# A change to a kernel

A Trainium2 kernel in raw Bass. Each change is traced through the code before it is run; then its result is given, and at the end why.

## The inputs

From the reference program:

~~~python
kernel_name = 'mk_sandwich_d1_jaxref_r4_401f01'
_drawn_inputs = setup_inputs
def setup_inputs(seed: int=0):
    np.random.seed(seed)
    _w = jnp.asarray
    def _L0_attn_setup():
        import jax, jax.numpy as jnp
        import numpy as np
        EMBED_DIM = 256
        NUM_HEADS = 16
        HEAD_DIM = EMBED_DIM // NUM_HEADS
        BATCH = 2
        SEQ = 512
        key = jax.random.key(seed)
        ks = jax.random.split(key, 9)
        f16 = jnp.float16
        def w(k):
            return (jax.random.normal(k, (EMBED_DIM, EMBED_DIM), dtype=jnp.float32) * 0.02).astype(f16)
        def b(k):
            return (jax.random.normal(k, (EMBED_DIM,), dtype=jnp.float32) * 0.02).astype(f16)
        hidden = (jax.random.normal(ks[0], (BATCH, SEQ, EMBED_DIM), dtype=jnp.float32) * 0.5).astype(f16)
        return {'hidden_states': hidden, 'wq': w(ks[1]), 'bq': b(ks[2]), 'wk': w(ks[3]), 'bk': b(ks[4]), 'wv': w(ks[5]), 'bv': b(ks[6]), 'wo': w(ks[7]), 'bo': b(ks[8])}
    _L0_attn_in = _L0_attn_setup()
    def _L0_ffn_setup():
        import jax, jax.numpy as jnp
        import numpy as np
        D, F, E, K = (256, 688, 8, 2)
        key = jax.random.key(seed)
        k0, k1, k2, k3, k4 = jax.random.split(key, 5)
        s = 0.02
        x = jax.random.normal(k0, (2, 128, D), jnp.float32)
        Ws = jax.random.normal(k1, (D, E), jnp.float32) * s
        bs = jnp.zeros((E,), jnp.float32)
        Wg = jax.random.normal(k2, (E, D, F), jnp.float32) * s
        Wu = jax.random.normal(k3, (E, D, F), jnp.float32) * s
        Wd = jax.random.normal(k4, (E, F, D), jnp.float32) * s
        return {'x': x, 'Ws': Ws, 'bs': bs, 'Wg': Wg, 'Wu': Wu, 'Wd': Wd}
    _L0_ffn_in = _L0_ffn_setup()
    _d = {'L0_attn_hidden_states': _L0_attn_in['hidden_states'], 'L0_attn_wq': _L0_attn_in['wq'], 'L0_attn_bq': _L0_attn_in['bq'], 'L0_attn_wk': _L0_attn_in['wk'], 'L0_attn_bk': _L0_attn_in['bk'], 'L0_attn_wv': _L0_attn_in['wv'], 'L0_attn_bv': _L0_attn_in['bv'], 'L0_attn_wo': _L0_attn_in['wo'], 'L0_attn_bo': _L0_attn_in['bo'], 'L0_ffn_Ws': _L0_ffn_in['Ws'], 'L0_ffn_bs': _L0_ffn_in['bs'], 'L0_ffn_Wg': _L0_ffn_in['Wg'], 'L0_ffn_Wu': _L0_ffn_in['Wu'], 'L0_ffn_Wd': _L0_ffn_in['Wd']}
    _x0 = _d['L0_attn_hidden_states']
    _d['L0_attn_hidden_states'] = jax.random.normal(jax.random.fold_in(jax.random.key(seed), 1), (8, 512, 256), dtype=_x0.dtype)
    del _x0
    return _d
def setup_inputs(seed=0):
    import zlib
    import numpy as np
    out = dict(_drawn_inputs(seed))
    spreads = {'L0_ffn_bs': (0.0, 0.1)}
    factors = {}
    for name, (base, spread) in spreads.items():
        noise = np.random.default_rng([zlib.crc32(name.encode()), seed]).standard_normal(out[name].shape)
        drawn = base * np.exp(spread * noise) if base else spread * noise
        out[name] = jnp.asarray(drawn.astype(out[name].dtype))
    for name, factor in factors.items():
        out[name] = (out[name] * factor).astype(out[name].dtype)
    return out
~~~

## The kernel

This version passes the check below. Parts that the changes do not touch are left out, as marked.

~~~python
from contextlib import ExitStack
import concourse.bass as bass
from concourse import mybir
ALU = mybir.AluOpType
ACT = mybir.ActivationFunctionType
AX = mybir.AxisListType
F32 = mybir.dt.float32
F16 = mybir.dt.float16
BF16 = mybir.dt.bfloat16
U32 = mybir.dt.uint32
P = 128
B, T, D = 8, 512, 256
H, HD = 16, 16
KD = D // P
QT = T // P
G, J = 4, 4
NT = B * QT
E, F = 8, 688
FC = -(-F // P)
FR = F - (FC - 1) * P
TILES_OF = ((0,), (1, 3), (2,))
FILLS = [(j, tiles) for tiles in TILES_OF for j in range(J)]
S_FILLS = [((j + J // 2) % J, tiles) for tiles in ((2, 0), (1,), (3,)) for j in range(J)]
CUTS = len(TILES_OF)
NF = len(FILLS)
def width(key_tiles):
    return sum(T - P * kt for kt in key_tiles)
P_COL = {(kt, j): sum(width(tiles) for _, tiles in FILLS[:i]) + width(tiles[:m])
         for i, (j, tiles) in enumerate(FILLS) for m, kt in enumerate(tiles)}
P_COLS = sum(width(tiles) for _, tiles in FILLS)
TOP = 2
TS = 2 * P
REGION = B * T + TS
TILES = (TOP * B * T + E * (TS - 1)) // TS
SPARE_TILES = TILES - TOP * B * T // TS
ROWS = E * REGION + (SPARE_TILES + 1) * TS
RESULTS = TOP * B * T + (E + SPARE_TILES + 1) * TS
W = D + 4
GU_UP = (FC - 1) * P
GU_LAST = 2 * GU_UP
GU = GU_LAST + P // 2 + FR
PV_LAG = 7
LN_EPS = 1e-5
LN_EPS16 = 2.0 ** -24 * 168
WSCALE = 256.0
HSCALE = 64.0
MASK = -10000.0
INV_SCALE = float(HD) ** 0.5
def hold(eng, sem, value, spare):
    eng.wait_ge(sem, value)
    eng.sem_inc(spare, 1)
class Chain:
    def __init__(self, eng, sem, spare):
        self.eng, self.sem, self.spare, self.base, self.n = eng, sem, spare, 0, 0
    def link(self, ins):
        ins.then_inc(self.sem, 1)
        self.n += 1
        hold(self.eng, self.sem, self.base + self.n, self.spare)
    def mark(self, ins):
        ins.then_inc(self.sem, 1)
        self.n += 1
    def settle(self):
        hold(self.eng, self.sem, self.base + self.n, self.spare)
    def rebase(self, base):
        self.base, self.n = base, 0
def build(nc, x, wq, wk, wv, wo, bq, bk, bv, bo, ws, bs, wg, wu, wd, out):
    x1_dram = nc.dram_tensor("x1_rows", [NT * P, D], F16).ap()
    xs_dram = nc.dram_tensor("dispatch_rows", [ROWS, W // 2], F32).ap()
    ys_dram = nc.dram_tensor("expert_rows", [RESULTS, D], F32).ap()
    outer = ExitStack()
    with outer:
        def sb(stack, name, shape, dt):
            return stack.enter_context(nc.sbuf_tensor(name, shape, dt))
        def sem(name):
            return outer.enter_context(nc.semaphore(name))
        spare = sem("spare")
        bank = [outer.enter_context(nc.psum_tensor(f"bank{i}", [P, 512], F32)) for i in range(8)]
        keep = {
            "ident": sb(outer, "ident", [P, P], F16),
            "gu": [sb(outer, f"gu_part{i}", [P, E * KD * GU], F16) for i in range(2)],
            "wd": [sb(outer, f"wd_part{i}", [P, E * FC * D], F16) for i in range(2)],
# ... lines 82 to 94 left out
def scatter_rows(gp, keep, xs_dram, part, parts):
    n = TOP * QT
    for i in range(part * n // parts, (part + 1) * n // parts):
        t, r = i // TOP, i % TOP
        gp.indirect_dma_start(
            out=xs_dram[:, :], in_=keep["rows"][:, t, r, :], in_offset=None,
            out_offset=bass.IndirectOffsetOnAxis(ap=keep["slot"][:, t, r:r + 1], axis=0),
        ).then_inc(keep["scattered"], 16)
def attention(nc, sb, sem, spare, bank, keep, x, wq, wk, wv, wo, bq, bk, bv, bo, ws, bs, wg, wu, wd,
              x1_dram, xs_dram):
    x_v = x.rearrange("b (t p) d -> b p t d", p=P)
    x1_v = x1_dram.rearrange("(b t p) d -> b p t d", t=QT, p=P)
    ident = keep["ident"]
    stack = ExitStack()
    with stack:
        wq_sb = sb(stack, "wq_sb", [P, KD, G, P], F16)
        wk_sb = sb(stack, "wk_sb", [P, KD, G, P], F16)
        wv_sb = sb(stack, "wv_sb", [P, KD, D], F16)
        wo_sb = sb(stack, "wo_sb", [P, KD, D], F16)
        bq16 = sb(stack, "bq16", [P, G], F16)
        bk16 = sb(stack, "bk16", [P, G], F16)
# ... lines 116 to 124 left out
        before = sb(stack, "before", [P, P], F16)
# ... lines 126 to 156 left out
        both = sb(stack, "both", [P, QT, E], F16)
# ... lines 158 to 168 left out
        S_BANK, ST_BANK = (bank[0], bank[1]), (bank[2], bank[3])
        PV_BANK, Q_BANK, K_BANK, M_BANK = bank[4], bank[5], bank[6], bank[7]
        M16 = M_BANK[:, :].bitcast(F16)
        spares = pT[:, 0:(SPARE_TILES + 1) * (TS // P) * W].rearrange("p (e t w) -> p e t w", t=TS // P, w=W)
        OUT = PV_BANK[:, :].rearrange("p (t j c) -> p t j c", t=QT, j=J)
        LOGITS = K_BANK[:, 0:QT * E].rearrange("p (t e) -> p t e", t=QT)
        RANKS = K_BANK[:, 64:64 + QT * E].rearrange("p (t e) -> p t e", t=QT)
        TOTAL = K_BANK[:, 128:128 + E]
# ... lines 177 to 179 left out
        pool_const = sem("pool_const")
        const_ready = sem("const_ready")
        zero_ready = sem("zero_ready")
        bias_ready = sem("bias_ready")
        var_ready = sem("var_ready")
        veps_ready = sem("veps_ready")
        std_ready = sem("std_ready")
        cen_ready = sem("cen_ready")
        rstd_ready = sem("rstd_ready")
        xn_ready = sem("xn_ready")
        v_out = sem("v_out")
        q_filled, q_taken = sem("q_filled"), sem("q_taken")
        k_filled, k_taken = sem("k_filled"), sem("k_taken")
        m_filled, m_taken = sem("m_filled"), sem("m_taken")
        s_mm = sem("s_mm")
        s_max = sem("s_max")
        st_mm = sem("st_mm")
        p_ready = sem("p_ready")
        pv_mm = sem("pv_mm")
        att_out = sem("att_out")
        x1_ready = sem("x1_ready")
        xn2_ready = sem("xn2_ready")
        x1_out = sem("x1_out")
        both_ready = sem("both_ready")
        dif_ready = sem("dif_ready")
        e1_ready = sem("e1_ready")
        slot_ready = sem("slot_ready")
        cut_ready = sem("cut_ready")
        ids_ready = sem("ids_ready")
        spare_ready = sem("spare_ready")
        copy_ready = sem("copy_ready")
        zeros_out = sem("zeros_out")
        dve_chain = sem("dve_chain")
        ws_chain = sem("ws_chain")
        y16_ready = sem("y16_ready")
        piece_in = [sem(f"piece_in{j}") for j in range(2)]
        hi_ready = sem("hi_ready")
        scaled_ready = sem("scaled_ready")
        lo_ready = sem("lo_ready")
        LAST = G * B - 1
        AT_Q, AT_K, AT_V, AT_MAXIMA = (1, 2), (3, 4), 5, (6, 7)
        AT_ATT_T, AT_NEXT_T, AT_Y, AT_XN2_T = ((0, 7), (0, 8)), ((0, 10), (0, 11)), ((1, 0), (1, 2)), (2, 11)
        AT_LOGITS, AT_RANKS = (3, 1), (3, 8)
        VALUES_AT = {8: (0, 1), 9: (2, 3), 10: (4, 5), 11: (6,)}
        LATE_AT = {0: (7,), 2: (8, 9), 3: (10, 11)}
        AT_TAKE_ATT, AT_TAKE_V = 4, 7
        AT_NEXT_NORM = ((0, 0), (0, 1), (0, 1), (0, 2), (0, 3), (0, 5), (0, 6))
        AT_FINISH = ((1, 1), (1, 3), (1, 4), (1, 5), (1, 6), (1, 7), (1, 8), (1, 9),
                     (2, 0), (2, 1), (2, 2), (2, 3), (2, 4), (2, 5), (2, 6), (2, 7), (2, 8), (2, 9))
        AT_ROUTE = ((3, 2), (3, 3), (3, 3), (3, 4), (3, 5), (3, 6))
        AT_SLOTS = ((3, 9), (3, 10), (3, 11), (3, 11))
        AT_SCATTER = ((0, 1), (0, 2), (1, 0), (1, 2))
        def uses_of():
            q, k, m = [], [], [("xnT", 0)]
            for g in range(G - 1):
                q.append(("q", g))
                k.append(("k", g))
                m.append(("v", g))
            q.append(("max", 0))
            for b in range(B + 1):
                for g in range(G):
                    grp, chain = G * b + g, b > 0
                    project = grp + 3 <= LAST
                    if chain and g == 1:
                        k.append(("y0", b - 1))
                        m.append(("y1", b - 1))
                    if chain and g == 3:
                        k.append(("logits", b - 1))
                    if project:
                        q.append(("q", grp + 3))
                        k.append(("k", grp + 3))
                        m.append(("v", grp + 3))
                    if grp + 1 <= LAST:
                        q.append(("max", grp + 1))
                    if chain and g == 0:
                        m.append(("attT", b - 1))
                    if g == 0 and b < B - 1:
                        m.append(("xnT", b + 1))
                    if chain and g == 2:
                        m.append(("xn2T", b - 1))
                    if chain and g == 3:
                        k.append(("ranks", b - 1))
            return {key: n for bank_uses in (q, k, m) for n, key in enumerate(bank_uses)}
        USE = uses_of()
        PIECES = 3 * E
        EARLY = 6
        PIECES_AT = {(b, g): tuple(range(EARLY + 2 * (G * b + g), min(EARLY + 2 * (G * b + g) + 2, PIECES)))
                     for b in range(B) for g in range(G)}
        def stage_of(n):
            which = n % 3
            if which == 1:
                return stage[n % 2][:, :]
            return stage[n % 2][:, 0:KD * F]
        def landed(n):
            return sum(16 * (2 if m % 3 == 1 else 1) for m in range(n % 2, n + 1, 2))
        def places(n, part):
            e, which = n // 3, n % 3
            if which == 1:
                return ((keep["wd"][part][:, e * (FC * D):(e + 1) * (FC * D)], stage_of(n)),)
            dst = keep["gu"][part][:, e * (KD * GU):(e + 1) * (KD * GU)].rearrange("p (k c) -> p k c", k=KD)
            src = stage_of(n).rearrange("p (k f) -> p k f", k=KD)
            at, last_at = (0, GU_LAST) if which == 0 else (GU_UP, GU_LAST + P // 2)
            return ((dst[:, :, at:at + GU_UP], src[:, :, 0:GU_UP]),
                    (dst[:, :, last_at:last_at + FR], src[:, :, GU_UP:F]))
        with nc.Block() as block:
            @block.sync
            def _(sp):
                def load_x(dst, b, signal):
                    sp.dma_start(dst[:, :, :], x_v[b, :, :, :]).then_inc(signal, 16)
                def load_piece(n):
# ... lines 290 to 292 left out
                    if which == 1:
# ... lines 294 to 296 left out
                        sp.dma_start(st[0:FR, (FC - 1) * D:FC * D], wd[e, (FC - 1) * P:F, :]).then_inc(signal, 16)
                    else:
                        sp.dma_start(stage_of(n).rearrange("p (k f) -> p k f", k=KD),
                                     (wg, None, wu)[which][e, :, :].rearrange("(k p) f -> p k f", p=P)
                                     ).then_inc(signal, 16)
                def batch(b):
                    first = EARLY + 2 + 2 * G * b
                    def pieces(lo, hi):
                        for n in range(first + lo, min(first + hi, PIECES)):
                            load_piece(n)
                    pieces(0, 2)
                    if b < B - 2:
                        sp.wait_ge(xn_ready, b + 2)
                        load_x(x_sb, b + 2, x_in)
                    pieces(2, 4)
                    if b:
                        sp.wait_ge(x1_ready, b)
                        sp.dma_start(x1_v[b - 1, :, :, :], x1[:, :, :]).then_inc(x1_out, 16)
                    load_x(xr_sb, b, xr_in)
                    pieces(4, 2 * G)
                sp.sem_inc(x1_out, 16)
                load_x(x_sb, 0, x_in)
                for dst, src in ((wq_sb[:, :, :, :], wq), (wk_sb[:, :, :, :], wk), (wv_sb[:, :, :], wv),
                                 (wo_sb[:, :, :], wo), (bq16[:, :], bq), (bk16[:, :], bk),
                                 (bv_sb[:, :], bv.partition_broadcast(P)),
                                 (bo_sb[:, :], bo.partition_broadcast(P)),
# ... lines 323 to 342 left out
            def _(pool):
# ... lines 344 to 347 left out
                ch.link(gp.memset(ones[:, :], 1.0))
                any_f = dict(allow_small_or_imprecise_dtypes=True)
                ch.link(gp.iota(spare_ids[:, :, :], [[TS, SPARE_TILES + 1], [1, TS // P]],
                                base=TOP * B * T + E * TS, channel_multiplier=TS // P, **any_f))
                ch.link(gp.iota(ids[:, :, :], [[TOP * P, QT], [1, TOP]], base=0, channel_multiplier=TOP, **any_f))
                pool.sem_inc(ids_ready, 1)
                ch.link(gp.iota(iota8[:, :], [[1, E]], base=0, channel_multiplier=0,
                                allow_small_or_imprecise_dtypes=True))
                ch.link(gp.iota(keep["fill"][:, :], [[REGION, E]], base=0, channel_multiplier=0,
                                allow_small_or_imprecise_dtypes=True))
                ch.link(gp.iota(keep["first"][:, :], [[REGION, E]], base=0, channel_multiplier=0,
                                allow_small_or_imprecise_dtypes=True))
                for part in keep["gu"]:
                    ch.link(gp.memset(part[:, :].rearrange("p (r c) -> p r c", c=GU)[:, :, GU_LAST + FR:GU_LAST + P // 2],
                                      0.0))
                ch.link(gp.memset(ident[:, :], 0.0))
                ch.link(gp.affine_select(out=ident[:, :], in_=ident[:, :], compare_op=ALU.not_equal, fill=1.0,
                                         base=0, pattern=[[-1, P]], channel_multiplier=1))
                ch.link(gp.memset(before[:, :], 0.0))
# ... lines 367 to 377 left out
                def rsqrt(n):
                    pool.wait_ge(var_ready, n + 1)
                    gp.tensor_scalar(veps[:, :], mv[:, :, 1], LN_EPS16, None, ALU.add).then_inc(veps_ready, 1)
                    pool.wait_ge(veps_ready, n + 1)
                    gp.tensor_tensor(std[:, :], veps[:, :], power[:, 0, :], ALU.pow).then_inc(std_ready, 1)
                    pool.wait_ge(std_ready, n + 1)
                    gp.tensor_tensor(rstd[:, :], std[:, :], power[:, 1, :], ALU.pow).then_inc(rstd_ready, 1)
                def low_part(n):
                    pool.wait_ge(scaled_ready, n + 1)
                    for (dst, src), (high, _) in zip(places(n, 1), places(n, 0)):
                        last = gp.tensor_tensor(dst, src, high, ALU.subtract)
                    last.then_inc(lo_ready, 1)
                def cut(grp, c):
                    pool.wait_ge(p_ready, NF * grp + J * (c + 1) + 2)
                    tiles = TILES_OF[c]
                    at = P_COL[tiles[0], 0]
                    banks = pT[:, at:at + J * width(tiles)].rearrange("p (j n) -> p j n", j=J)
                    for kt in tiles:
                        at = P_COL[kt, 0] - P_COL[tiles[0], 0]
                        diagonal = banks[:, :, at:at + P]
                        last = gp.affine_select(out=diagonal, in_=diagonal, compare_op=ALU.is_ge, fill=0.0, base=0,
                                                pattern=[[0, J], [1, P]], channel_multiplier=-1)
                    last.then_inc(cut_ready, 1)
                def batch(b):
                    first, in_last, scattering = b == 0, b == B - 1, b >= 2
                    for g in range(G):
                        for c in range(CUTS):
                            at = (g, c)
                            if at == (0, 0) and not in_last:
                                rsqrt(1 if first else 3 * b - 1)
                            cut(G * b + g, c)
                            if at == (1, 1) and not first:
                                rsqrt(3 * b - (1 if in_last else 0))
                            if at == (2, 0) and not first:
                                rsqrt(3 * b + 1 - (1 if in_last else 0))
                            if c < len(PIECES_AT[b, g]):
                                low_part(PIECES_AT[b, g][c])
                            if at in AT_SCATTER and scattering:
                                if at == AT_SCATTER[0]:
                                    pool.wait_ge(slot_ready, b - 1)
                                    pool.wait_ge(copy_ready, b - 1)
                                scatter_rows(gp, keep, xs_dram, AT_SCATTER.index(at), len(AT_SCATTER))
# ... lines 420 to 430 left out
            def _(act):
# ... lines 432 to 437 left out
                def take_xnT(b):
                    act.wait_ge(m_filled, USE["xnT", b] + 1)
                    sc.activation(xnT[:, :, :], m16, ACT.Copy).then_inc(m_taken, 1)
                def take_q(grp):
                    act.wait_ge(q_filled, USE["q", grp] + 1)
                    sc.activation(qT[:, grp % G, :], Q_BANK[:, :], ACT.Identity, bias=bq_sb[:, grp % G:grp % G + 1]
                                  ).then_inc(q_taken, 1)
                def take_k(grp):
                    act.wait_ge(k_filled, USE["k", grp] + 1)
                    sc.activation(kT[:, grp % G, :], K_BANK[:, :], ACT.Identity, bias=bk_sb[:, grp % G:grp % G + 1]
                                  ).then_inc(k_taken, 1)
                def take_q_max(grp):
                    act.wait_ge(q_filled, USE["max", grp] + 1)
                    sc.activation(qT[:, grp % G, :], Q_BANK[:, :], ACT.Copy).then_inc(q_taken, 1)
                def high_part(n):
                    act.wait_ge(piece_in[n % 2], landed(n))
                    for dst, src in places(n, 0):
                        last = sc.activation(dst, src, ACT.Copy, scale=WSCALE)
                    last.then_inc(hi_ready, 1)
                def scale_stage(n):
                    act.wait_ge(hi_ready, n + 1)
                    sc.activation(stage_of(n), stage_of(n), ACT.Copy, scale=WSCALE).then_inc(scaled_ready, 1)
                def take_attT(b):
                    act.wait_ge(m_filled, USE["attT", b] + 1)
                    sc.activation(attT[:, :, :], m16, ACT.Copy).then_inc(m_taken, 1)
                def take_xn2T(b):
                    act.wait_ge(m_filled, USE["xn2T", b] + 1)
                    sc.activation(attT[:, :, :], m16, ACT.Copy).then_inc(m_taken, 1)
                def copy_rows(b):
                    act.wait_ge(xn2_ready, b + 1)
                    sc.activation(rows16[:, :, 1, 0:D], xn2, ACT.Copy).then_inc(copy_ready, 1)
                def weight(b):
                    act.wait_ge(dif_ready, b + 1)
                    sc.activation(e1[:, :], dif[:, :], ACT.Exp).then_inc(e1_ready, 1)
                def batch(b, first, in_last):
                    for g in range(G):
                        grp = G * b + g
                        for i, (j, tiles) in enumerate(FILLS):
                            lo, hi = P_COL[tiles[0], j], P_COL[tiles[0], j] + width(tiles)
                            act.wait_ge(st_mm, NF * grp + i + 1)
                            act.wait_ge(pv_mm, NF * grp + i + 1)
                            sc.activation(pT[:, lo:hi], ST_BANK[i % 2][:, 0:hi - lo], ACT.Exp,
                                          scale=1.0 / INV_SCALE).then_inc(p_ready, 1)
                            if i == AT_Q[1] + 1 and grp + 3 <= LAST:
                                take_q(grp + 3)
                            if i == AT_K[1] + 1 and grp + 3 <= LAST:
                                take_k(grp + 3)
                            if i == AT_MAXIMA[1] + 1 and grp < LAST:
                                take_q_max(grp + 1)
                            if (g, i) == (0, 9) and not first:
                                take_attT(b - 1)
                            if (g, i) == (0, 11) and not in_last:
                                take_xnT(b + 1)
                            if (g, i) == (3, 0) and not first:
                                take_xn2T(b - 1)
                            if (g, i) == (3, 2) and not first:
                                copy_rows(b - 1)
                            if (g, i) == (3, 5) and not first:
                                weight(b - 1)
                            if i in (3, 7) and i // 4 < len(PIECES_AT[b, g]):
                                high_part(PIECES_AT[b, g][i // 4])
                            if i in (4, 8) and i // 4 <= len(PIECES_AT[b, g]):
                                scale_stage(PIECES_AT[b, g][i // 4 - 1])
# ... lines 501 to 519 left out
            def _(dve):
# ... lines 521 to 531 left out
                HALVES = (range(QT // 2), range(QT // 2, QT))
                def norm_stats(src, half):
                    for t in HALVES[half]:
                        last = v.bn_stats(stats[:, t, :], src[:, t, :])
                    if half:
                        ch.mark(last)
                def norm_moments(n):
                    ch.settle()
                    for t in range(QT):
                        last = v.bn_aggr(mv[:, t, :], stats[:, t, :])
                    last.then_inc(var_ready, 1)
                def norm_centre(src, n, half):
                    if half == 0:
                        dve.wait_ge(var_ready, n + 1)
                    for t in HALVES[half]:
                        last = v.tensor_scalar(cen[:, t, :], src[:, t, :], mv[:, t, 0:1], None, ALU.subtract)
                    if half:
                        last.then_inc(cen_ready, 1)
                def norm_scale(dst, n, half):
                    if half == 0:
                        dve.wait_ge(cen_ready, n + 1)
                        dve.wait_ge(rstd_ready, n + 1)
                    for t in HALVES[half]:
                        last = v.tensor_scalar(dst[:, t, :], cen[:, t, :], rstd[:, t:t + 1], None, ALU.mult)
                    return last
                def take_v(grp):
# ... lines 558 to 560 left out
                    v.tensor_copy(v16[:, :, :], M_BANK[:, 0:QT * J * HD].rearrange("p (t c) -> p t c", t=QT)
                                  ).then_inc(m_taken, 1)
                    dve.wait_ge(m_taken, USE["v", grp] + 1)
                    g = grp % G
                    for t in range(QT):
# ... lines 566 to 569 left out
                def maxima(grp, g, i):
                    j, tiles = S_FILLS[i]
                    at = 0
                    dve.wait_ge(s_mm, NF * grp + i + 1)
                    for qt in tiles:
                        n = P * (qt + 1)
                        last = v.tensor_tensor_reduce(
                            out=unused[:, i % 2, at:at + n], in0=S_BANK[i % 2][:, at:at + n], in1=mask[:, T - n:T],
                            scale=-1.0, scalar=3.0e38, op0=ALU.add, op1=ALU.min,
                            accum_out=nmax[:, g % 2, qt, 32 * j + HD:32 * j + HD + 1])
                        at += n
                    last.then_inc(s_max, 1)
                def take_att(grp, g):
                    dve.wait_ge(pv_mm, NF * (grp + 2))
                    o = PV_BANK[:, :].rearrange("p (t j c) -> p t j c", t=QT, j=J)
                    ch.link(v.reciprocal(rden[:, :, :], o[:, :, :, HD]))
                    for t in range(QT):
                        last = v.tensor_tensor(att[:, t, 64 * g:64 * (g + 1)].rearrange("p (j d) -> p j d", j=J),
                                               o[:, t, :, 0:HD],
                                               rden[:, t, :].unsqueeze(2).broadcast_to([P, J, HD]), ALU.mult)
                    last.then_inc(att_out, 1)
                def take_y(b, half):
                    filled, taken, source = ((k_filled, k_taken, K_BANK), (m_filled, m_taken, M_BANK))[half]
                    dve.wait_ge(filled, USE[f"y{half}", b] + 1)
                    v.tensor_copy(y[:, 2 * half:2 * half + 2, :], source[:, :].rearrange("p (t d) -> p t d", t=2)
                                  ).then_inc(taken, 1)
                def bias_y(b):
                    dve.wait_ge(k_taken, USE["y0", b] + 1)
                    dve.wait_ge(m_taken, USE["y1", b] + 1)
                    for t in range(QT):
                        last = v.tensor_tensor(y[:, t, :], y[:, t, :], bo_sb[:, :], ALU.add)
                    last.then_inc(y16_ready, 1)
                def add_x(b):
                    ch.settle()
                    dve.wait_ge(xr_in, 16 * b + 16)
                    dve.wait_ge(x1_out, 16 * b + 16)
                    v.tensor_tensor(x1[:, :, :], xr_sb[:, :, :], y[:, :, :], ALU.add).then_inc(x1_ready, 1)
# ... lines 607 to 640 left out
                def route(b, at):
                    if at == 0:
                        dve.wait_ge(k_filled, USE["logits", b] + 1)
                        v.tensor_tensor(logit[:, :, :], LOGITS, bs_sb[:, :].unsqueeze(1).broadcast_to([P, QT, E]),
                                        ALU.add).then_inc(k_taken, 1)
                    elif at == 1:
                        dve.wait_ge(k_taken, USE["logits", b] + 1)
                        for t in range(QT):
                            last = v.max(top[:, t, :], logit[:, t, :])
# ... lines 650 to 669 left out
                def slots(b, at):
                    if at == 0:
                        dve.wait_ge(k_filled, USE["ranks", b] + 1)
                        ch.mark(v.tensor_tensor(row[:, :, :], RANKS,
                                                keep["fill"][:, :].unsqueeze(1).broadcast_to([P, QT, E]), ALU.add))
                        dve.wait_ge(e1_ready, b + 1)
                        ch.mark(v.tensor_scalar(den[:, :], e1[:, :], 1.0, None, ALU.add))
                    elif at == 1:
                        ch.settle()
                        v.tensor_tensor(keep["fill"][:, :], keep["fill"][:, :], TOTAL, ALU.add).then_inc(k_taken, 1)
                        v.reciprocal(wts[:, :, 0], den[:, :])
                        for r in range(TOP):
# ... lines 682 to 696 left out
                def next_norm(b, n, at, first=False):
# ... lines 698 to 705 left out
                    elif at in (5, 6):
                        if at == 5 and not first:
                            dve.wait_ge(m_filled, USE["xnT", b - 1] + 1)
                        last = norm_scale(xn, n, at - 5)
                        if at == 6:
                            last.then_inc(xn_ready, 1)
                def batch(b, first, in_last):
                    for g in range(G):
                        grp = G * b + g
                        ahead = grp + 2 <= LAST
                        if ahead:
                            dve.wait_ge(q_filled, USE["max", grp] + 1)
                        for i in range(NF):
                            if ahead:
                                maxima(grp + 2, (g + 2) % G, i)
                            if i == AT_TAKE_ATT and not (first and g == 0):
                                if g == 1 and not first:
                                    dve.wait_ge(m_filled, USE["attT", b - 1] + 1)
                                take_att(grp - 1, (g - 1) % G)
                            for n, at in enumerate(AT_NEXT_NORM):
                                if at == (g, i) and not in_last:
                                    next_norm(b + 1, 1 if first else 3 * b - 1, n)
                            for n, at in enumerate(AT_FINISH):
                                if at == (g, i) and not first:
                                    finish(b - 1, 3 * b - (1 if in_last else 0), n)
                            for n, at in enumerate(AT_ROUTE):
                                if at == (g, i) and not first:
                                    route(b - 1, n)
                            for n, at in enumerate(AT_SLOTS):
                                if at == (g, i) and not first:
                                    slots(b - 1, n)
                            if i == AT_TAKE_V and grp + 3 <= LAST:
                                take_v(grp + 3)
                for at in range(len(AT_NEXT_NORM)):
                    next_norm(0, 0, at, first=True)
                dve.wait_ge(bias_ready, 2)
                dve.wait_ge(w_in, 16 * 10)
# ... lines 743 to 750 left out
                for n in range(3):
                    src = ws_f if n == 0 else ws_r
                    wch.link(v.tensor_copy(ws_part[:, :, n, :], src[:, :, :]))
                    if n < 2:
# ... lines 755 to 765 left out
            def _(pe):
                mm = nc.tensor.matmul
                def transpose4(key, src, halves):
                    if 0 in halves:
                        pe.wait_ge(m_taken, USE[key])
                    for k in halves:
                        for t in range(QT):
                            last = nc.tensor.transpose(M16[:, T * k + P * t:T * k + P * (t + 1)],
                                                       src[:, t, P * k:P * (k + 1)], ident[:, :])
                    if KD - 1 in halves:
                        last.then_inc(m_filled, 1)
                def project_q(grp, k):
                    if k == 0:
                        pe.wait_ge(q_taken, USE["q", grp])
                    last = mm(Q_BANK[:, :], wq_sb[:, k, grp % G, :], xnT[:, k, :], start=(k == 0), stop=(k == KD - 1))
                    if k == KD - 1:
                        last.then_inc(q_filled, 1)
                def project_k(grp, k):
                    if k == 0:
                        pe.wait_ge(k_taken, USE["k", grp])
                    last = mm(K_BANK[:, :], wk_sb[:, k, grp % G, :], xnT[:, k, :], start=(k == 0), stop=(k == KD - 1))
                    if k == KD - 1:
                        last.then_inc(k_filled, 1)
                def project_v(grp):
                    g = grp % G
                    pe.wait_ge(m_taken, USE["v", grp])
                    for t in range(QT):
                        for k in range(KD):
                            last = mm(M_BANK[:, 64 * t:64 * (t + 1)], xnT[:, k, P * t:P * (t + 1)],
                                      wv_sb[:, k, 64 * g:64 * (g + 1)], start=(k == 0), stop=(k == KD - 1))
                    last.then_inc(m_filled, 1)
                def scores_qk(g, i):
                    (j, tiles), at = S_FILLS[i], 0
                    for qt in tiles:
                        n = P * (qt + 1)
                        last = mm(S_BANK[i % 2][:, at:at + n], qT[32 * j:32 * j + 32, g, P * qt:P * (qt + 1)],
                                  kT[32 * j:32 * j + 32, g, 0:n], start=True, stop=True)
                        at += n
                    last.then_inc(s_mm, 1)
                def scores_kq(g, i):
                    (j, tiles), at = FILLS[i], 0
                    for kt in tiles:
                        n = T - P * kt
                        last = mm(ST_BANK[i % 2][:, at:at + n], kT[32 * j:32 * j + 32, g, P * kt:P * (kt + 1)],
                                  qT[32 * j:32 * j + 32, g, P * kt:T], start=True, stop=True)
                        at += n
                    last.then_inc(st_mm, 1)
                def add_maxima(grp, half):
                    g = grp % G
                    if half == 0:
                        pe.wait_ge(s_max, NF * (grp + 1))
                        pe.wait_ge(q_taken, USE["max", grp])
                        mm(Q_BANK[:, :], ident[:, :], qT[:, g, :], start=True, stop=False)
                    else:
                        for t in range(QT):
                            last = mm(Q_BANK[:, P * t:P * (t + 1)], nmax[:, g % 2, t, :], ident[:, :],
                                      start=False, stop=(t == QT - 1))
                        last.then_inc(q_filled, 1)
                def values(grp, i):
                    g = grp % G
                    j, tiles = FILLS[i]
                    if i == 0 and grp:
                        pe.wait_ge(att_out, grp)
                    if i == 0:
                        pe.wait_ge(v_out, grp + 1)
                    if j == 0:
                        pe.wait_ge(cut_ready, CUTS * grp + i // J + 1)
                    for kt in tiles:
                        for qt in range(kt, QT):
                            at = P_COL[kt, j] + P * (qt - kt)
                            last = mm(OUT[:, qt, j, 0:HD + 1], pT[:, at:at + P], va[:, g, kt, j, :],
                                      start=(i == 0 and qt == 0), stop=(i == NF - 1 and qt == QT - 1))
                    last.then_inc(pv_mm, 1)
                def project_out(b, half):
                    filled, taken, target = ((k_filled, k_taken, K_BANK), (m_filled, m_taken, M_BANK))[half]
                    pe.wait_ge(m_taken, USE["attT", b] + 1)
                    pe.wait_ge(taken, USE[f"y{half}", b])
                    for t in (2 * half, 2 * half + 1):
                        for k in range(KD):
                            last = mm(target[:, D * (t % 2):D * (t % 2 + 1)], attT[:, k, P * t:P * (t + 1)],
                                      wo_sb[:, k, :], start=(k == 0), stop=(k == KD - 1))
                    last.then_inc(filled, 1)
                def logits(b):
                    pe.wait_ge(m_taken, USE["xn2T", b] + 1)
                    pe.wait_ge(k_taken, USE["logits", b])
                    for t in range(QT):
                        for s in range(3 * KD):
                            last = mm(LOGITS[:, t, :], attT[:, s // 3, P * t:P * (t + 1)], ws_part[:, s // 3, s % 3, :],
                                      start=(s == 0), stop=(s == 3 * KD - 1))
                    last.then_inc(k_filled, 1)
                def ranks(b):
                    pe.wait_ge(both_ready, b + 1)
                    pe.wait_ge(k_taken, USE["ranks", b])
                    for t in range(QT):
                        for s in range(t + 1):
                            mm(RANKS[:, t, :], (before if s == t else ones)[:, :], both[:, s, :],
                               start=(s == 0), stop=(s == t))
                    for s in range(QT):
                        last = mm(TOTAL, ones[:, :], both[:, s, :], start=(s == 0), stop=(s == QT - 1))
                    last.then_inc(k_filled, 1)
                def batch(b, first, in_last):
                    for g in range(G):
                        grp = G * b + g
                        ahead, project, chain = grp + 2 <= LAST, grp + 3 <= LAST, not first
                        pe.wait_ge(q_taken, USE["max", grp] + 1)
                        if ahead:
                            pe.wait_ge(q_taken, USE["q", grp + 2] + 1)
                            pe.wait_ge(k_taken, USE["k", grp + 2] + 1)
                        for i in range(NF):
                            pe.wait_ge(p_ready, NF * grp + i + 1)
                            scores_kq(g, i)
                            if ahead:
                                pe.wait_ge(s_max, NF * (grp + 2) + i - 1)
                                scores_qk((g + 2) % G, i)
                            if grp:
                                for n in LATE_AT.get(i, ()):
                                    values(grp - 1, n)
                            for n in VALUES_AT.get(i, ()):
                                values(grp, n)
                            if project:
                                if i == AT_Q[0] and g == 1:
                                    pe.wait_ge(m_taken, USE["xnT", b + 1] + 1)
                                if i in AT_Q:
                                    project_q(grp + 3, AT_Q.index(i))
                                if i in AT_K:
                                    project_k(grp + 3, AT_K.index(i))
                                if i == AT_V:
                                    project_v(grp + 3)
                            if i in AT_MAXIMA and grp < LAST:
                                add_maxima(grp + 1, AT_MAXIMA.index(i))
                            if chain:
                                if (g, i) == AT_ATT_T[0]:
                                    pe.wait_ge(att_out, grp)
                                if (g, i) in AT_ATT_T:
                                    transpose4(("attT", b - 1), att, (AT_ATT_T.index((g, i)),))
                                if (g, i) in AT_Y:
                                    project_out(b - 1, AT_Y.index((g, i)))
                                if (g, i) == AT_XN2_T:
                                    pe.wait_ge(xn2_ready, b)
                                    transpose4(("xn2T", b - 1), xn2, range(KD))
                                if (g, i) == AT_LOGITS:
                                    logits(b - 1)
                                if (g, i) == AT_RANKS:
                                    ranks(b - 1)
                            if not in_last:
                                if (g, i) == AT_NEXT_T[0]:
                                    pe.wait_ge(xn_ready, b + 2)
                                if (g, i) in AT_NEXT_T:
                                    transpose4(("xnT", b + 1), xn, (AT_NEXT_T.index((g, i)),))
                pe.wait_ge(const_ready, 1)
                pe.wait_ge(xn_ready, 1)
                transpose4(("xnT", 0), xn, range(KD))
                pe.wait_ge(w_in, 16 * 10)
                pe.wait_ge(m_taken, USE["xnT", 0] + 1)
                def first_scores(grp):
                    pe.wait_ge(k_taken, USE["k", grp] + 1)
                    for i in range(NF):
                        n = NF * grp + i
                        if n >= 2:
                            pe.wait_ge(s_max, n - 1)
                        scores_qk(grp, i)
                for g in range(G - 1):
                    for k in range(KD):
                        project_q(g, k)
                    for k in range(KD):
                        project_k(g, k)
                    project_v(g)
                pe.wait_ge(q_taken, USE["q", G - 2] + 1)
                first_scores(0)
                for half in range(2):
                    add_maxima(0, half)
                first_scores(1)
                for b in range(B):
                    batch(b, b == 0, b == B - 1)
                for at in sorted(LATE_AT):
                    for n in LATE_AT[at]:
# ... lines 942 to 946 left out
                pe.wait_ge(xn2_ready, B)
                transpose4(("xn2T", B - 1), xn2, range(KD))
                logits(B - 1)
                ranks(B - 1)
def experts(nc, sb, sem, spare, bank, keep, x1_all, x1_in, x1_dram, xs_dram, ys_dram):
    NTILE = TILES
    PAIRS = (NTILE - 1) // 2
    UNROLL = 4
    TAIL = [(i // 2, i % 2) for i in range(2 * PAIRS, NTILE)]
    TT = TS // P
    CP = FC // 2
    M_MAX = B * T // TS
    ident, gu_part, wd_part = keep["ident"], keep["gu"], keep["wd"]
    stack = ExitStack()
    with stack:
# ... lines 962 to 988 left out
        G_BANK, U_BANK, Y_BANK = bank[0:3], bank[3:6], bank[6:8]
# ... lines 990 to 1007 left out
        def block_of(n):
            if n < CP - 1:
                return slice(0, P), n, slice(0, 2 * TS), G_BANK[n][:, :], U_BANK[n][:, :]
            c = CP - 1
            if n == c:
                return slice(0, P), c, slice(0, TS), G_BANK[c][:, 0:TS], G_BANK[c][:, TS:2 * TS]
            both = U_BANK[c][:, 0:TS]
            return slice(0, FR), c, slice(TS, 2 * TS), both[0:FR, :], both[P // 2:P // 2 + FR, :]
        NB = CP + 1
        def rows_of(dram, row):
            return dram[bass.ds(row, TS), :].rearrange("(t p) d -> p t d", p=P)
        with nc.Block() as block:
            @block.sync
            def _(sp):
                def load(h, j):
                    row = sp.value_load(table[0:1, 0, bass.ds(2 * h + j, 1)], min_val=0, max_val=ROWS - TS)
                    sp.dma_start(xin[j][:, :, :], rows_of(xs_dram, row)).then_inc(xin_in[j], 16)
# ... lines 1025 to 1035 left out
                def reload(h, j):
                    hold(sp, xT_mm, 2 * h + j + 1, spare)
                    hold(sp, taken, 2 * h + j + 1, spare)
                    load(h + 1, j)
# ... lines 1040 to 1045 left out
            def _(pool):
                gp = nc.gpsimd
                any_f = dict(allow_small_or_imprecise_dtypes=True)
                gp.iota(iota_m[:, :], [[TS, M_MAX]], base=0, channel_multiplier=0, **any_f).then_inc(consts, 1)
                gp.iota(iota_i[:, :], [[1, NTILE]], base=0, channel_multiplier=0, **any_f).then_inc(consts, 1)
# ... lines 1051 to 1054 left out
                def store(h, j):
                    hold(pool, y_ready, 2 * h + j + 2, spare)
                    for t in range(TT):
                        gp.indirect_dma_start(
                            out=ys_dram[:, :], in_=y_sb[j][:, t, :], in_offset=None,
                            out_offset=bass.IndirectOffsetOnAxis(ap=dest[j][:, t:t + 1], axis=0),
                        ).then_inc(ys_out[j], 16)
# ... lines 1062 to 1071 left out
                def take_xT(i, j):
                    act.wait_ge(xT_mm, i + 1)
                    sc.activation(xT[j][:, :, :], XT16.rearrange("p (k t) -> p k t", k=KD), ACT.Copy
                                  ).then_inc(xT_ready, 1)
                def tile(i, j, is_last):
                    def silu(n):
                        rows, c, cols, gate, _ = block_of(n)
                        act.wait_ge(up_mm, NB * i + n + 1)
                        sc.activation(act_g[rows, c, cols], gate, ACT.Silu, scale=1.0 / WSCALE
                                      ).then_inc(silu_ready, 1)
                    def high(n):
                        rows, c, cols, _, _ = block_of(n)
                        act.wait_ge(hid_ready, NB * i + n + 1)
                        act.wait_ge(down_mm, i + 1)
                        sc.activation(h1[rows, c, cols], hid[rows, c, cols], ACT.Copy).then_inc(h1_ready, 1)
# ... lines 1087 to 1134 left out
                    def hidden(n):
                        rows, c, cols, _, other = block_of(n)
                        dve.wait_ge(silu_ready, NB * i + n + 1)
                        v.scalar_tensor_tensor(hid[rows, c, cols], other, HSCALE / WSCALE, act_g[rows, c, cols],
                                               ALU.mult, ALU.mult).then_inc(hid_ready, 1)
                    def low(n):
                        rows, c, cols, _, _ = block_of(n)
                        dve.wait_ge(h1_ready, NB * i + n + 1)
                        v.tensor_tensor(h2[rows, c, cols], hid[rows, c, cols], h1[rows, c, cols], ALU.subtract
                                        ).then_inc(h2_ready, 1)
# ... lines 1145 to 1165 left out
            def _(pe):
                mm = nc.tensor.matmul
                def transpose_rows(h, j):
                    pe.wait_ge(xin_in[j], 16 * h + 16)
                    for k in range(KD):
                        for t in range(TT):
                            last = nc.tensor.transpose(XT16[:, TS * k + P * t:TS * k + P * (t + 1)],
                                                       xin16[j][:, t, P * k:P * (k + 1)], ident[:, :])
                    last.then_inc(xT_mm, 1)
# ... lines 1175 to 1192 left out
                def expert_of(i):
                    return pe.value_load(table[0:1, 1, bass.ds(i, 1)], min_val=0, max_val=E - 1)
# ... lines 1195 to 1214 left out
                def tile(h, j, is_last, expert):
                    i = 2 * h + j
                    col_gu, col_d = expert * (KD * GU), expert * (FC * D)
                    pe.wait_ge(xT_ready, i + 1)
                    for c in range(CP):
                        up(i, j, c, col_gu)
                    if not is_last:
                        pe.wait_ge(silu_ready, NB * i + 1)
                        transpose_rows(h + j, 1 - j)
                    pe.wait_ge(y_ready, i + 1)
                    return down(i, col_d, is_last)
# ... lines 1226 to 1228 left out
                LOOPS = (NTILE - 1) // UNROLL
# ... lines 1230 to 1236 left out
def combine(nc, sb, sem, spare, x1_all, x1_in, ys_dram, out):
    TT = 2
    N = NT // TT
    RING = 4
# ... lines 1241 to 1267 left out
                def load(h, r):
                    sp.dma_start(ys[r][:, :, :], ys_v[RING * h + r, :, :, :]).then_inc(ys_in[r], 16)
                def store(h, r):
                    hold(sp, fin, RING * h + r + 3, spare)
                    sp.dma_start(out_v[RING * h + r, :, :, :], res[r % 2][:, :, :]).then_inc(stored[r % 2], 16)
# ... lines 1273 to 1286 left out
            def _(pool):
                gp = nc.gpsimd
                gp.memset(eps[:, :], LN_EPS).then_inc(eps_ready, 1)
                pool.sem_inc(fin, 2)
                pool.wait_ge(x1_in, 16)
                with pool.Fori(0, N // 2) as h:
                    for j in range(2):
                        n = 2 * h + j
                        pool.wait_ge(stored[j], 16 * h + 16)
                        pool.wait_ge(nrm_ready, n + 1)
                        gp.tensor_tensor(res[j][:, :, :], nrm[j][:, :, :], x1_all[:, bass.ds(n * TT, TT), :],
                                         ALU.add).then_inc(fin, 1)
# ... lines 1299 to 1301 left out
                def root(h, r):
                    act.wait_ge(var_ready, RING * h + r + 1)
                    nc.scalar.activation(std[r][:, :], mv[r][:, :, 1], ACT.Sqrt, bias=eps[:, 0:1]).then_inc(std_ready, 1)
                def normalise(h, r):
                    n, j = RING * h + r, r % 2
                    act.wait_ge(shift_ready, n + 1)
                    act.wait_ge(fin, n + 1)
                    for t in range(TT):
                        last = nc.scalar.activation(nrm[j][:, t, :], total[r][:, t, :], ACT.Identity,
                                                    bias=shift[r][:, t:t + 1], scale=rstd[r][:, t:t + 1])
                    last.then_inc(nrm_ready, 1)
# ... lines 1313 to 1360 left out
_OUT = ("out_0", (B, T, D), "float32")
def kernel(**inputs):
# ... lines 1363 to 1366 left out
    def by_head(w):
        w = w.T.reshape(KD, P, G, J, HD)
        r = np.zeros((KD, P, G, J, 32), w.dtype)
        r[..., :HD] = w
        return np.ascontiguousarray(r.reshape(KD, P, G, P).transpose(1, 0, 2, 3))
    def bias_by_head(b, fill):
        r = np.zeros((G, J, 32), b.dtype)
        r[..., :HD] = b.reshape(G, J, HD)
        r[..., HD] = fill
        return np.ascontiguousarray(r.reshape(G, P).T)
    def by_slice(w):
        return np.ascontiguousarray(w.T.reshape(KD, P, D).transpose(1, 0, 2))
# ... lines 1379 to 1388 left out
    args = [nc.dram_tensor(k, v.shape, mybir.dt.from_np(v.dtype), kind="ExternalInput").ap()
            for k, v in arrays.items()]
    out = nc.dram_tensor(_OUT[0], _OUT[1], mybir.dt.from_np(np.dtype(_OUT[2])), kind="ExternalOutput").ap()
# ... lines 1392 to 1395 left out
~~~

## The check

Each version is built for the chip and then run in the instruction-level simulator with its race detector on. The run must end, and the outputs must be finite and agree with the reference within bounds. A version can fail by a data race, a semaphore race, a deadlock, NaN or inf, wrong values, a read of memory that it has not written, or a refusal by the build. The simulator fills memory that was never written with NaN and refuses most reads of bytes that still belong to an earlier tile.

## Change 1, to the kernel above

~~~diff
--- before.py
+++ after.py
@@ -222,6 +222,7 @@
         AT_LOGITS, AT_RANKS = (3, 1), (3, 8)
         VALUES_AT = {8: (0, 1), 9: (2, 3), 10: (4, 5), 11: (6,)}
         LATE_AT = {0: (7,), 2: (8, 9), 3: (10, 11)}
+        AT_WARM_M, AT_WARM_K, WARM = 4, 7, 3
         AT_TAKE_ATT, AT_TAKE_V = 4, 7
         AT_NEXT_NORM = ((0, 0), (0, 1), (0, 1), (0, 2), (0, 3), (0, 5), (0, 6))
         AT_FINISH = ((1, 1), (1, 3), (1, 4), (1, 5), (1, 6), (1, 7), (1, 8), (1, 9),
@@ -863,6 +864,10 @@
                     for s in range(QT):
                         last = mm(TOTAL, ones[:, :], both[:, s, :], start=(s == 0), stop=(s == QT - 1))
                     last.then_inc(k_filled, 1)
+                def keep_warm(target, n):
+                    for _ in range(n):
+                        mm(target[:, :], ident[:, :], wo_sb[:, :, :].rearrange("p k d -> p (k d)"),
+                           start=True, stop=True)
                 def batch(b, first, in_last):
                     for g in range(G):
                         grp = G * b + g
@@ -893,6 +898,17 @@
                                     project_v(grp + 3)
                             if i in AT_MAXIMA and grp < LAST:
                                 add_maxima(grp + 1, AT_MAXIMA.index(i))
+                            if i == AT_WARM_M and g != 1:
+                                if project:
+                                    pe.wait_ge(m_taken, USE["v", grp + 3])
+                                keep_warm(M_BANK, WARM)
+                            if i >= AT_WARM_K:
+                                if i == AT_WARM_K and project:
+                                    pe.wait_ge(k_taken, USE["k", grp + 3] + 1)
+                                if (g, i) != AT_RANKS or not chain:
+                                    keep_warm(K_BANK, WARM)
+                            if i == 0 and (g != 1 or not chain):
+                                keep_warm(K_BANK, WARM)
                             if chain:
                                 if (g, i) == AT_ATT_T[0]:
                                     pe.wait_ge(att_out, grp)
~~~

### Trace

1. Hunks in order.
 - Hunk 1 adds the constants `AT_WARM_M, AT_WARM_K, WARM = 4, 7, 3`. No memory is touched.
 - Hunk 2 adds `keep_warm(target, n)`: three matmuls with `start=True, stop=True` over all 512 columns of a bank, from `ident` and `wo_sb`. No semaphore is incremented.
 - Hunk 3 adds three call sites in the tensor engine's `batch`: M_BANK at i=4 when g != 1; K_BANK at i>=7 except (3,8) with chain; K_BANK at i=0 unless g=1 with chain. Two waits are added, on `m_taken` and `k_taken`.

2. Operands. `wo_sb` is [P, 2, 256] F16, viewed as [P, 512]; `ident` is [P, P] F16. The output is 512 fp32 columns, exactly one bank, which the Trainium skill gives as the limit of one matmul output. `wo_sb` arrives under `w_in`, and the tensor engine passes `pe.wait_ge(w_in, 16 * 10)` before its first batch. `ident` is covered by `const_ready`. The operands are legal and written.

3. M_BANK at i=4. Does a result still sit there unread? With `project`, `pe.wait_ge(m_taken, USE["v", grp + 3])` demands that every M use before that one was taken. For g=0 those include the last xn2T; for g=2, y1; for g=3, xn2T from (2,11). After the warm, `project_v` at i=5 begins each column range with `start=(k == 0)`, and no other M group is open. This closes for all groups with grp+3 <= 31.

4. M_BANK without `project` (b=7, g=2 and 3, no wait).
 - At g=2, y1 was written at (1,2). Before that, `values(29, 0)` at grp 29, i=8 waited on `att_out` >= 29, set by `take_att(28)` on the vector engine at (1,4). Which `finish` step calls `take_y` lies in left-out lines.
 - At g=3, `take_xn2T` follows exp i=0 on the scalar engine, and i=4 waits `p_ready` for exp 2, which that queue runs later.
 No failure is claimed here.

5. K_BANK at i=0.
 - b=0, g=0: uses k0 to k2 are done, since `pe.wait_ge(k_taken, USE["k", grp + 2] + 1)` with grp=0 waits for k2.
 - g=1 with chain is skipped, where `project_out` half 0 fills the bank.
 - g=2: k of grp+3 was waited for in the preceding group at i=7.
 - g=3: the same, and logits come only at (3,1), after the warm.
 This closes except for what (3,8) leaves behind at the next g=0.

6. K_BANK at i>=7 for b=0. At i=7 the wait `k_taken >= USE["k", grp + 3] + 1` shows that the scalar engine's `take_k` (issued after exp i=5) has finished reading. With `not chain` there is no ranks use, so the warms at 7 to 11 overwrite a spent bank. This closes.

7. K_BANK at i>=7 for b>=1, g=0 to 2. At g=0 the last K use is k of grp+3, covered. At g=1, y0 precedes k in `uses_of`, so the same count covers it. g=2 likewise. For b=7 at g=1 there is no added wait, but `s_max >= NF * 31 + 6` at i=7 places maxima i=5 behind it. The position of `take_y` is again left out, so this stays open and is not needed.

8. K_BANK at g=3 with chain, taken with b=1, grp=7. Here project is true (10 <= 31).
 - i=7: wait for k10 taken, then warm. Logits were taken earlier in the count. Fine.
 - i=8: the warm is skipped because (3,8) equals `AT_RANKS`. Further down in the same iteration `ranks(0)` writes RANKS (columns 64 to 95) and TOTAL (128 to 135) and ends with `last.then_inc(k_filled, 1)`.
 - i=9: `(g, i) != AT_RANKS` is true, so `keep_warm(K_BANK, 3)` runs with `start=True` over all 512 columns, RANKS and TOTAL included.
 So the exclusion covers the iteration whose warm would come before `ranks` anyway, and not the three after it. Has the vector engine read the bank by then?

9. The readers. `slots(b - 1, 0)` sits at (3,9): it waits `k_filled` for ranks, then reads `RANKS` into `row`. `slots(.., 1)` at (3,10) reads `TOTAL` and only then does `.then_inc(k_taken, 1)`. So the bank is free only once `k_taken` reaches `USE["ranks", 0] + 1`.

10. Does any wait of the tensor engine between `ranks` and the i=9 warm imply that?
 - `pe.wait_ge(p_ready, NF * 7 + 10)`: set by the scalar engine's exp, which waits on `st_mm` and `pv_mm`; the waits on the vector engine ahead of it in that queue, those of `copy_rows(0)` and `weight(0)`, are for work before `slots(0, 0)`.
 - `pe.wait_ge(s_max, NF * 9 + 8)`: reached by maxima i=7 of group 9; on the vector queue `slots(0, 0)` stands after maxima i=9, so this proves nothing about it.
 - `values(7, 2)` and `values(7, 3)`: fills with j=2 and 3, so no `cut_ready` wait, and `att_out` is waited for only at i=0 of FILLS.
 - `k_taken`: the added wait is guarded by `i == AT_WARM_K`, which is 7, before `ranks` was issued.
 None orders the warm after the read. In the other direction, the vector engine waits only for `k_filled` from `ranks`; its maxima i=9 waits for `s_mm` of `scores_qk` at i=9, issued before the warm. So the read and the overwrite have nothing between them.

11. Size of the conflict. A tensor engine write and a vector engine read hit the same bank, all quadrants, unordered. The Trainium skill's PSUM page says such a pair on one bank × quadrant at once is not arbitrated: it raises `PSUM_COLLISION`, and the reader gets wrong data. The warms at i=10 and 11, and at i=0 of batch 2, add further chances against the reads of RANKS and TOTAL.

12. Consequence for values. Since maxima i=9 needs scores issued just before the warm, the read would often see `ident.T @ wo_sb` in place of ranks. Slots and fill counts would then be garbage, with scatter indices possibly astray. That comes after the unordered pair itself.

13. Other faults: deadlock? The added waits name uses filled earlier. `m_taken` USE v is the same wait that `project_v` makes next; `k_taken` for grp+3 follows `project_k` at i=3 and 4. No cycle results. At b=7, g=3, i=7 the warm after logits has no wait either, a later candidate of the same kind.

14. Weighing. The certain fault is at b=1, (3,9): the warm matmul on K_BANK against the vector engine's RANKS read, unordered on every schedule. Wrong values rank behind it as its result. The forecast is that the race detector stops the run on K_BANK.

Verdict before the run: it fails with a data race (chance of passing: 3 in 100).

### Result

The version failed with a data race.

~~~text
PsumBankConflict: PSUM bank conflict (core 0): DVE READ(bank6) and the earlier PE WRITE(bank6) both use PSUM bank 6, partitions 0-31, and nothing orders them: the earlier instruction is PE instruction #993 and engine DVE is only synchronized with PE instructions through #982.
Prior Instruction I-6236 :  PE Matmult out=[dt.float32@bank6_set:[[512, 128], [1, 512]]] in=[dt.float16@wo_sb_set:[[512, 128], [1, 512]], dt.float16@ident_set:[[128, 128], [1, 128]]] start_tensor_calc=True stop_tensor_calc=True tile_size=(128, 128) tile_position=(0, 0) 
Current Instruction I-2994 : DVE TensorTensor wait:S[k_filled]>=14 out=[dt.float32@row_set:[[32, 128], [1, 32]]] in=[dt.float32@bank6_set+64:[[512, 128], [1, 32]], dt.float32@fill_set:[[8, 128], [0, 4], [1, 8]]] op=AluOpType.add  update:S[dve_chain]++1
~~~

## Trying a fix

Steps 8 to 10: `k_filled` >= 14 is `ranks(0)`, PE #982 its signal; I-6236 (#993) is an (3,9) warm, I-2994 the `RANKS` read on bank6. The (3,10), (3,11) and next-batch i=0 warms, and final-batch warms without `project`, likewise need skipping or `k_taken`/`m_taken` waits.

~~~diff
--- before.py
+++ after.py
@@ -902,11 +902,16 @@
                                 if project:
                                     pe.wait_ge(m_taken, USE["v", grp + 3])
+                                else:
+                                    pe.wait_ge(m_taken, USE["xn2T", b - 1] + (1 if g == G - 1 else 0))
                                 keep_warm(M_BANK, WARM)
                             if i >= AT_WARM_K:
-                                if i == AT_WARM_K and project:
-                                    pe.wait_ge(k_taken, USE["k", grp + 3] + 1)
-                                if (g, i) != AT_RANKS or not chain:
+                                if i == AT_WARM_K:
+                                    pe.wait_ge(k_taken, USE["k", grp + 3] + 1 if project else
+                                               USE["ranks" if g == G - 1 else "logits", b - 1])
+                                if (g, i) < AT_RANKS or not chain:
                                     keep_warm(K_BANK, WARM)
                             if i == 0 and (g != 1 or not chain):
+                                if g == 0:
+                                    pe.wait_ge(k_taken, USE["k", grp + 3])
                                 keep_warm(K_BANK, WARM)
                             if chain:
~~~

With chain, no K_BANK warm runs from (3,8) to the end of g=3; at g=0, i=0 the wait counts the ranks as taken. That count is the one `project_k` demands at i=3 anyway. In batch 7 the new waits cover y0, logits, y1 and xn2T. The risk is a deadlock through left-out lines, but every awaited take depends only on tensor work issued earlier, so a pass is likely. Chance of passing: 89 in 100.

The patched version passed the check.

The patch removes the reported pair by leaving out the K_BANK warm calls at (3,9), (3,10) and (3,11) in batches 1 to 7, and it orders the warm at g=0, i=0 after the reads with `k_taken`. The run tests no hunk alone, and the patched version was not run on a chip. In the try, "PE #982 its signal" is wrong: maxima i=9 waits for the later `scores_qk` at i=9, and the eight `values` matmuls and three warms after that signal lead to #993, the last (3,9) warm. The M_BANK warm at (3,4) of batch 7 did not "need" a wait: `p_ready` already covers it. Whether the batch 7 warms that follow y0 or y1 needed one turns on left-out lines.

## Why change 1 failed

Deciding rule, from the PSUM page and the message: two engines on one bank and quadrant need an order between them that semaphores make, directly or through other instructions. Before the change each later K_BANK fill waited for `k_taken` first. A chip could be harmed (not run): the page reports an unarbitrated collision where the two accesses meet, and an overwrite that lands before the read destroys the ranks.

The trace in hindsight. Steps 8 to 10 decided it. Step 5 is false where it says "g=2: k of grp+3 was waited for in the preceding group" and, for g=3, "the same": at b=7 those groups are 29 and 30, grp+3 is 32 and 33, so no such wait runs. Step 7's "g=2 likewise" fails the same way at group 30. Step 11 is too wide at i=0 of batch 2: the `s_max` wait there needs maxima i=10 of group 9, which stand after the RANKS read, so the TOTAL read alone is exposed. Steps 4 and 7 left `take_y` open because its call lies in left-out lines; the result does not settle that. Step 13's second candidate, b=7 (3,7) after logits, stands: `p_ready` starts at 2 (the `+ 2` in the wait of `cut` shows it), so the `p_ready` wait at i=7 needs only exp 5, which the scalar engine runs before `weight(b - 1)` at (3,5), and so it proves nothing about the vector engine's read of LOGITS at (3,2). The failing run did not reach that point; the patched version has a direct `k_taken` wait there. Step 12's wrong values were never reached by the run.

To carry over. When filler matmuls are added to a shared PSUM bank, check for each iteration after a real result is written, not only the iteration that writes it, that the tensor engine waits for something that comes after the read, such as the reader's taken count. Repeat the check in the last groups, where guards such as `project` drop the wait.
